# End-of-kernel schedule: one row block of the last unit finished in two halves, one by vector-engine transposes and one by tensor-engine turns and direct row matmuls

A Trainium2 kernel in Tile, reviewed for correctness before it was run.

## The reference

~~~python
import numpy as np
import jax
import jax.numpy as jnp
def _softmax(x, axis=-1):
    return jax.nn.softmax(x, axis=axis)
def _gelu(x):
    return jax.nn.gelu(x, approximate=True)
def _silu(x):
    return jax.nn.silu(x)
def _sigmoid(x):
    return jax.nn.sigmoid(x)
def _layernorm(x, axis=-1, eps=1e-05):
    m = jnp.mean(x, axis=axis, keepdims=True)
    v = jnp.var(x, axis=axis, keepdims=True)
    return (x - m) / jnp.sqrt(v + eps)
def _scatter_add(tgt, idx, src, axis=0):
    return tgt.at[idx].add(src)
def _segment_sum(src, seg, n):
    return jax.ops.segment_sum(src, seg, n)
kernel_name = 'mk_cond_resid_d1_seqx_r4_d36b50'
def setup_inputs(seed: int=0):
    np.random.seed(seed)
    _w = jnp.asarray
    def _rec_inputs():
        import jax
        import jax.numpy as jnp
        _rk = jax.random.key(seed)
        x = -0.0005207 + 1.001 * jax.random.normal(jax.random.fold_in(_rk, 1), (8, 512, 256), jnp.float32)
        _lenS = 512 - jax.random.randint(jax.random.fold_in(_rk, 7), (8,), 0, max(1, 512 // 4) + 1, jnp.int32)
        _lenS2 = 512 - jax.random.randint(jax.random.fold_in(_rk, 8), (8,), 0, max(1, 512 // 4) + 1, jnp.int32)
        fside_Bx8_0 = jax.random.uniform(jax.random.fold_in(_rk, 11), (8, 8), jnp.float32, 0.0, 0.556406)
        condB_sharedgateprob = jax.random.uniform(jax.random.fold_in(_rk, 12), (8,), jnp.float32, 0.0, 0.794948)
        return (x, fside_Bx8_0, condB_sharedgateprob)
    x, fside_Bx8_0, condB_sharedgateprob = _rec_inputs()
    def _L0_cond_setup():
        import jax, jax.numpy as jnp
        import numpy as np
        E, B, S, D, F = (8, 2, 256, 256, 1024)
        key = jax.random.key(seed)
        ks = jax.random.split(key, 9)
        sc_d = 1.0 / np.sqrt(D)
        sc_f = 1.0 / np.sqrt(F)
        hidden_states = jax.random.normal(ks[0], (B, S, D), dtype=jnp.float32)
        gating_probs = jax.nn.softmax(jax.random.normal(ks[1], (B, E), dtype=jnp.float32), axis=-1)
        shared_gate_prob = jax.nn.sigmoid(jax.random.normal(ks[2], (B, 1), dtype=jnp.float32))
        Wg = jax.random.normal(ks[3], (E, D, F), dtype=jnp.float32) * sc_d
        Wu = jax.random.normal(ks[4], (E, D, F), dtype=jnp.float32) * sc_d
        Wd = jax.random.normal(ks[5], (E, F, D), dtype=jnp.float32) * sc_f
        Sg = jax.random.normal(ks[6], (D, F), dtype=jnp.float32) * sc_d
        Su = jax.random.normal(ks[7], (D, F), dtype=jnp.float32) * sc_d
        Sd = jax.random.normal(ks[8], (F, D), dtype=jnp.float32) * sc_f
        return {'hidden_states': hidden_states, 'gating_probs': gating_probs, 'shared_gate_prob': shared_gate_prob, 'Wg': Wg, 'Wu': Wu, 'Wd': Wd, 'Sg': Sg, 'Su': Su, 'Sd': Sd}
    _L0_cond_all = _L0_cond_setup()
    _L0_cond_in = {k: v for k, v in _L0_cond_all.items() if k in ('Wg', 'Wu', 'Wd', 'Sg', 'Su', 'Sd')}
    del _L0_cond_all
    return {'x': x, 'fside_Bx8_0': fside_Bx8_0, 'condB_sharedgateprob': condB_sharedgateprob, 'L0_cond_Wg': _L0_cond_in['Wg'], 'L0_cond_Wu': _L0_cond_in['Wu'], 'L0_cond_Wd': _L0_cond_in['Wd'], 'L0_cond_Sg': _L0_cond_in['Sg'], 'L0_cond_Su': _L0_cond_in['Su'], 'L0_cond_Sd': _L0_cond_in['Sd']}
def reference(x, fside_Bx8_0, condB_sharedgateprob, L0_cond_Wg, L0_cond_Wu, L0_cond_Wd, L0_cond_Sg, L0_cond_Su, L0_cond_Sd):
    import jax
    import jax.numpy as jnp
    def _L0_cond_ref(hidden_states, gating_probs, shared_gate_prob, Wg, Wu, Wd, Sg, Su, Sd):
        import jax, jax.numpy as jnp
        import numpy as np
        E, B, S, D, F = (8, 2, 256, 256, 1024)
        h = hidden_states
        g = jnp.einsum('bsd,edf->ebsf', h, Wg)
        u = jnp.einsum('bsd,edf->ebsf', h, Wu)
        expert_outs = jnp.einsum('ebsf,efd->ebsd', jax.nn.silu(g) * u, Wd)
        expert_output = jnp.einsum('be,ebsd->bsd', gating_probs, expert_outs)
        shared = jnp.einsum('bsf,fd->bsd', jax.nn.silu(h @ Sg) * (h @ Su), Sd)
        sg = shared_gate_prob[:, :, None]
        return (1.0 - sg) * expert_output + sg * shared
    x = x + _L0_cond_ref(x, fside_Bx8_0, condB_sharedgateprob[:, None], L0_cond_Wg, L0_cond_Wu, L0_cond_Wd, L0_cond_Sg, L0_cond_Su, L0_cond_Sd)
    return x
~~~

## The kernel before

This version passed the check below.

Parts that the change does not touch are left out, as marked.

~~~python
from contextlib import ExitStack
import concourse.bass as bass
import concourse.tile as tile
from concourse import mybir
from concourse.bass import ts
from concourse.masks import make_identity
from concourse._compat import with_exitstack
F32 = mybir.dt.float32
AF = mybir.ActivationFunctionType
ALU = mybir.AluOpType
PSUM = bass.MemoryType.PSUM
@with_exitstack
def kernel_body(
    ctx: ExitStack,
    tc: tile.TileContext,
    x: bass.AP,
    gates: bass.AP,
    shared_gate: bass.AP,
    Wg: bass.AP,
    Wu: bass.AP,
    Wd: bass.AP,
    Sg: bass.AP,
# ... lines 23 to 25 left out
):
    nc = tc.nc
    B, S, D = x.shape
    E, _, F = Wg.shape
    P = 128
    NT = S // P
    NE = E + 1
    NI = 4
    GRP = F // (NI * P)
    NH = B // NI
    CI = (0.0, 1.0, -1.0, 2.0)
    PAIRS = ((1, 0), (0, 2), (3, 0), (1, 2), (3, 1), (3, 2))
    STARRED = 3
    OWN = (0, 1, 2, 3)
    const = ctx.enter_context(tc.tile_pool(name="const", bufs=1))
    wpool = ctx.enter_context(tc.tile_pool(name="w", bufs=5))
    atpool = ctx.enter_context(tc.tile_pool(name="at", bufs=3))
    upool = ctx.enter_context(tc.tile_pool(name="u", bufs=3))
    xpool = ctx.enter_context(tc.tile_pool(name="xp", bufs=4))
    vpool = ctx.enter_context(tc.tile_pool(name="v", bufs=3))
    bpool = ctx.enter_context(tc.tile_pool(name="b", bufs=2))
    ppool = ctx.enter_context(tc.tile_pool(name="p", bufs=6))
    ddpool = ctx.enter_context(tc.tile_pool(name="dd", bufs=8))
    hpool = ctx.enter_context(tc.tile_pool(name="h", bufs=11))
    sumpool = ctx.enter_context(tc.tile_pool(name="sum", bufs=8))
    tpool = ctx.enter_context(tc.tile_pool(name="t", bufs=2))
    apool = ctx.enter_context(tc.tile_pool(name="ap", bufs=1))
    zpool = ctx.enter_context(tc.tile_pool(name="z", bufs=6))
    spool = ctx.enter_context(tc.tile_pool(name="s", bufs=4))
    dpool = ctx.enter_context(tc.tile_pool(name="d", bufs=2))
    iopool = ctx.enter_context(tc.tile_pool(name="io", bufs=2))
    dram = ctx.enter_context(
        tc.tile_pool(name="dram", bufs=1, space=bass.MemoryType.DRAM)
    )
    ps_g = ctx.enter_context(tc.tile_pool(name="ps_g", bufs=3, space=PSUM))
    ps_o = ctx.enter_context(tc.tile_pool(name="ps_o", bufs=1, space=PSUM))
    ident = const.tile([P, P], F32, name="ident")
# ... lines 63 to 67 left out
    coef = const.tile([P, NE, B], F32, name="coef")
    NG = B * E + B
    NB = -(-NG // 32)
    gates_in = zpool.tile([P, 4, NB * 32], F32, tag="z", name="gates_in")
    gall = const.tile([P, NB * 32], F32, name="gall")
# ... lines 73 to 90 left out
    def make_coef():
        rest = const.tile([P, B], F32, name="rest")
# ... lines 93 to 102 left out
    def new_po(name, turns=False):
# ... lines 104 to 108 left out
        return ps_o.tile([P, S], F32, tag=f"po{k}", name=name), k
# ... lines 110 to 114 left out
    def load_rows(pool, tag, b, first=False):
        rows = []
        for c in range(2):
            t = pool.tile([P, 2, D], F32, tag=tag, name=f"xin{b}_{c}")
# ... lines 119 to 137 left out
    def first_products(u, rows, spare):
        xt = xhub[0, 0] = xpool.tile([P, 2, S], F32, tag="x", name="x0_0")
# ... lines 140 to 144 left out
        for m in range(2):
            u.bank[0, 0, m] = new_bank(u, m, "c00")
        def half(t, c):
            return t.rearrange("d (l t h) -> d l t h", l=4, h=32)[:, :, 2 * c : 2 * c + 2]
        def bring(c, k):
# ... lines 150 to 168 left out
    def turn_x(h, rows):
        for i in range(1, NI):
            xt = xpool.tile([P, 2, S], F32, tag="x", name=f"x{h}_{i}")
# ... lines 172 to 182 left out
            for n_, k in enumerate((1, 0)):
# ... lines 184 to 186 left out
                else:
                    ve.scalar_tensor_tensor(
                        xt[:, 0], xt[:, 1], -CI[i], pt, ALU.mult, ALU.add
                    )
                if n_ == 1:
                    xhub[h, i] = xt
                yield
    def prepare(h):
        def tile_of(name):
            return iopool.tile([P, 2, S], F32, tag="io", name=f"{name}{h}")
        for i in range(NI):
            to = xdram[h, i] = dram.tile([P, 2, S], F32, tag=f"xd{h}_{i}", name=f"xd{h}_{i}")
            rows = [
                zpool.tile([P, S], F32, tag="z", name=f"xin{i}_{k}_{h}") for k in range(2)
            ]
            load_turned(rows, NI * h + i)
            yield
            yield
            both = tile_of(f"xt{i}_")
            for k in (1, 0):
                ve.transpose(both[:, k], rows[k])
                if k == 0 and CI[i] != 0.0:
                    ve.scalar_tensor_tensor(
                        both[:, 0], both[:, 1], -CI[i], both[:, 0], ALU.mult, ALU.add
                    )
                yield
            yield
            for k in (1, 0):
                nc.sync.dma_start(to[:, k], both[:, k])
            yield
        for p, (i, j) in enumerate(PAIRS):
            d = CI[i] - CI[j]
            to = dram.tile([P, 3, S], F32, tag=f"xs{h}_{p}", name=f"xs{h}_{p}")
            at = {}
            for n in (i, j):
                at[n] = tile_of(f"f{p}_{n}_")
                nc.sync.dma_start(at[n], xdram[h, n])
            yield
            yield
            v, B_i, B_j = at[i][:, 0], at[i][:, 1], at[j][:, 1]
            gp.tensor_tensor(v, v, at[j][:, 0], ALU.subtract)
            if d != 1.0:
                gp.tensor_scalar(v, v, 1.0 / d, 0.0, ALU.mult, ALU.add)
            yield
            gp.tensor_tensor(B_j, v, B_j, ALU.add)
            yield
            gp.tensor_tensor(B_i, v, B_i, ALU.add)
            yield
            yield
            yield
            for k, made in enumerate((v, B_j, B_i)):
                nc.sync.dma_start(to[:, k], made)
            scratch[h, p] = to
            yield
    def load_x(h, i):
        xhub[h, i] = xpool.tile([P, 2, S], F32, tag="x", name=f"x{h}_{i}")
        nc.sync.dma_start(xhub[h, i], xdram[h, i])
    def x_difference(u, p):
        i, j = PAIRS[p]
        v = vpool.tile([P, S], F32, tag="v", name=f"v{u.name}_{p}")
        if (u.h, p) not in scratch:
            d = CI[i] - CI[j]
            made = ve.tensor_sub(v, xhub[u.h, i][:, 0], xhub[u.h, j][:, 0])
            if p >= 2:
                tc.keep_in_program_order(made)
            elif d != 1.0:
                nc.scalar.mul(v, v, 1.0 / d)
        else:
            nc.sync.dma_start(v, scratch[u.h, p][:, 0])
        u.V[p] = v
    def x_scaled(u, p):
# ... lines 258 to 260 left out
    def x_first_sum(u, p):
        b = u.VB[p] = bpool.tile([P, 2, S], F32, tag="b", name=f"b{u.name}_{p}")
        made = (gp if p == 4 else ve).tensor_tensor(
            b[:, 0], u.V[p], xhub[u.h, PAIRS[p][1]][:, 1], ALU.add
        )
        if p not in (0, 4):
            tc.keep_in_program_order(made)
    def x_sums(u, p):
        i, j = PAIRS[p]
        v = u.V[p]
        if (u.h, p) not in scratch:
            if p not in u.VB:
                x_first_sum(u, p)
            b = u.VB[p]
            made = (gp if p < 5 else ve).tensor_tensor(
                b[:, 1], v, xhub[u.h, i][:, 1], ALU.add
            )
            if p == 5:
                tc.keep_in_program_order(made)
            scratch[u.h, p] = dram.tile(
# ... lines 281 to 283 left out
        else:
            b = u.VB[p] = bpool.tile([P, 2, S], F32, tag="b", name=f"b{u.name}_{p}")
            nc.sync.dma_start(b, scratch[u.h, p][:, 1:3])
    def store_forms(u):
        for to, v, b in u.store:
            nc.sync.dma_start(to[:, 0], v)
            nc.sync.dma_start(to[:, 1:3], b)
        u.store = []
    ones = nc.const_aps.tensor(1.0, [P, S], mybir.dt.bfloat16)
    def fill(bank, n=S):
        nc.tensor.matmul(bank[:, 0:n], ones[:, 0:P], ones[:, 0:n], start=True, stop=True)
    def touch_banks():
        banks = [
            pool.tile([P, S], F32, tag=tag, name=f"touch{tag}{k}")
            for pool, tag, n in ((ps_g, "g0", 3), (ps_g, "g1", 3))
            for k in range(n)
        ]
        warm = const.tile([P, 1], F32, name="warm")
# ... lines 302 to 307 left out
    units = []
    for h in range(NH):
        for e in range(NE):
            for g in range(GRP):
# ... lines 312 to 316 left out
                u.raw, u.at, u.U, u.W, u.V, u.VB = {}, {}, {}, {}, {}, {}
                u.Ps, u.Ds, u.f, u.bank, u.h_ = {}, {}, {}, {}, {}
                u.sg, u.rows, u.cols, u.X, u.store = {}, {}, {}, {}, []
                u.sums = []
                u.ad, u.Ud, u.Wd = {}, {}, {}
                units.append(u)
    def load_w(u, i, queues=(nc.sync, nc.sync)):
        if i not in u.raw:
            u.raw[i] = wpool.tile([P, 2, 2, P], F32, tag="w", name=f"w{u.name}_{i}")
        t = u.raw[i]
        for m, queue in enumerate(queues):
            queue.dma_start(
                t[:, m],
                weights(u.e)[m][:, ts(NI * u.g + i, P)].rearrange(
                    "(k p) f -> p k f", p=P
                ),
            )
    def doubles(u, i):
        u.at[i] = atpool.tile([P, 2, P], F32, tag="at", name=f"at{u.name}_{i}")
        tc.keep_in_program_order(nc.scalar.mul(u.at[i], u.raw[i][:, :, 0], CI[i]))
        u.a2 = dpool.tile([P, NI, P], F32, tag="a2", name=f"a2{u.name}", bufs=1)
        tc.keep_in_program_order(nc.scalar.mul(u.a2, u.raw_d[:, :, 0:P], 2.0))
    def make_at(u, i):
        raw = u.raw[i]
# ... lines 341 to 343 left out
        if i in u.at:
            gp.tensor_tensor(u.at[i], u.at[i], raw[:, :, 1], ALU.add)
            return
        t = atpool.tile([P, 2, P], F32, tag="at", name=f"at{u.name}_{i}")
        at_of(t, CI[i], raw[:, :, 0], raw[:, :, 1])
        u.at[i] = t
    def at_of(t, c, a, A):
        if c == -1.0:
            gp.tensor_tensor(t, A, a, ALU.subtract)
        else:
            gp.tensor_tensor(t, a, A, ALU.add)
            if c == 2.0:
                gp.tensor_tensor(t, t, a, ALU.add)
    def w_difference(u, p):
        i, j = PAIRS[p]
        U = upool.tile([P, 2, P], F32, tag="u", name=f"u{u.name}_{p}")
        gp.tensor_tensor(U, u.at[i], u.at[j], ALU.subtract)
        u.U[p] = U
    def w_sums(u, p):
        i, j = PAIRS[p]
        d = CI[i] - CI[j]
        W = bpool.tile([P, 2, 2, P], F32, tag="wb", name=f"wb{u.name}_{p}")
        a = [u.raw[k][:, :, 0] for k in (i, j)]
        if d != 1.0:
            for r in range(2):
                nc.scalar.mul(W[:, r], a[r], d)
                a[r] = W[:, r]
        gp.tensor_tensor(W[:, 0], u.U[p], a[0], ALU.subtract)
        gp.tensor_tensor(W[:, 1], a[1], u.U[p], ALU.subtract)
        u.W[p] = W
    def load_d(u):
        t = dpool.tile([P, NI, D], F32, tag="wd", name=f"wd{u.name}")
        r0 = NI * u.g * P
        nc.sync.dma_start(
            t, weights(u.e)[2][r0 : r0 + NI * P].rearrange("(c p) d -> p c d", p=P)
        )
        u.raw_d = t
    def make_ad(u):
        a, A = u.raw_d[:, :, 0:P], u.raw_d[:, :, P : 2 * P]
        t = dpool.tile([P, NI - 1, P], F32, tag="ad", name=f"ad{u.name}")
        if u.n == 0:
            u.a2 = dpool.tile([P, NI, P], F32, tag="a2", name=f"a2{u.name}", bufs=1)
        for i in range(NI):
            u.ad[i] = A[:, i]
            if CI[i] != 0.0:
                u.ad[i] = t[:, i - 1]
                if CI[i] == 2.0 and u.n:
                    gp.tensor_tensor(u.ad[i], u.a2[:, i], A[:, i], ALU.add)
                else:
                    at_of(u.ad[i], CI[i], a[:, i], A[:, i])
        if u.n == 0:
            nc.scalar.mul(u.a2, a, 2.0)
    def d_forms(u, p):
        i, j = PAIRS[p]
        lo, hi = min(i, j), max(i, j)
        U = upool.tile([P, P], F32, tag="ud", name=f"ud{u.name}_{p}", bufs=6)
        gp.tensor_tensor(U, u.ad[i], u.ad[j], ALU.subtract)
        W = upool.tile([P, 2, P], F32, tag="wd", name=f"wd{u.name}_{p}", bufs=6)
        at, d = U.unsqueeze(1).to_broadcast([P, 2, P]), CI[i] - CI[j]
        for c, a in ((2.0, u.a2), (1.0, u.raw_d)):
            if d >= c:
                gp.tensor_tensor(W, at, a[:, lo : hi + 1 : hi - lo, 0:P], ALU.subtract)
                at, d = W, d - c
        u.Ud[p] = U
        u.Wd[p] = {lo: W[:, 0], hi: W[:, 1]}
    def new_bank(u, m, name, spare=False):
        if spare and u.n == 0:
            turned[m] = False
            return ps_o.tile([P, S], F32, tag=f"po{m}", name=f"{name}{m}_{u.name}")
        return ps_g.tile([P, S], F32, tag=f"g{m}", name=f"{name}{m}_{u.name}")
    def finish(u, m, i, j, bank):
        if m == 0:
            s = spool.tile([P, S], F32, tag="sg", name=f"sg{i}{j}_{u.name}")
            nc.scalar.activation(s, bank, AF.Silu)
            u.sg[i, j] = s
        else:
            b = NI * u.h + j
            t = hpool.tile([P, S], F32, tag="h", name=f"h{i}{j}_{u.name}")
            ve.scalar_tensor_tensor(
                t, u.sg[i, j], coef[:, u.e, b : b + 1], bank, ALU.mult, ALU.mult
            )
            u.h_[i, j] = t
    def P_step(u, i, m):
        if (i, i, m) not in u.bank:
            bank = u.bank[i, i, m] = new_bank(u, m, f"c{i}{i}", i == 3)
            nc.tensor.matmul(
                bank, u.raw[i][:, m, 0], xhub[u.h, i][:, 0], start=True, stop=True
            )
        bank = u.bank[i, i, m]
        if i < 3:
            t = ppool.tile([P, S], F32, tag="p", name=f"P{i}{m}_{u.name}")
            nc.scalar.copy(t, bank)
            u.Ps[i, m] = t
        for p, (k, j) in enumerate(PAIRS):
            if max(k, j) == i:
                o = u.Ps[min(k, j), m]
                t = o
                if i < 3:
                    t = zpool.tile([P, S], F32, tag="z", name=f"f{k}{j}{m}_{u.name}")
# ... lines 443 to 447 left out
    def Q_step(u, i, m):
        bank = u.bank[i, i, m]
        nc.tensor.matmul(
            bank, u.at[i][:, m], xhub[u.h, i][:, 1],
            start=False, stop=True, skip_group_check=True,
        )
        t = ddpool.tile([P, S], F32, tag="dd", name=f"D{i}{m}_{u.name}")
# ... lines 455 to 458 left out
        finish(u, m, i, i, bank)
        if not ahead:
            nc.scalar.copy(t, bank)
    def seed(u, p, ms=(0, 1)):
# ... lines 463 to 466 left out
    def R1_step(u, p, m):
        i, j = PAIRS[p]
        bank = u.bank[j, i, m]
        nc.tensor.matmul(
            bank, u.U[p][:, m], u.V[p], start=False, stop=True, skip_group_check=True
        )
        if (u.n, p, m) != (0, 5, 1):
# ... lines 474 to 481 left out
    def R_step(u, p, m, r):
        i, j = PAIRS[p] if r == 0 else PAIRS[p][::-1]
        bank = u.bank[i, j, m]
        nc.tensor.matmul(
            bank, u.W[p][:, r, m], u.VB[p][:, r],
            start=False, stop=True, skip_group_check=True,
        )
        if r == 1:
            ve.tensor_add(bank, bank, u.Ds[j, m])
        finish(u, m, i, j, bank)
    def h_sums(u, p):
        i, j = PAIRS[p]
        if not starred(u, p):
            return
        u.X[p] = tpool.tile([P, S], F32, tag="t", name=f"X{p}_{u.name}")
        ve.tensor_sub(u.X[p], u.h_[j, i], u.h_[i, j])
        for k, l in ((i, j), (j, i)):
            for which, n in (("rows", k), ("cols", l)):
                u.sums.append((which, n, (k, l)))
    def add_sum(u):
        which, n, at = u.sums.pop(0)
        sums = getattr(u, which)
        first = n not in sums
        if first:
            sums[n] = sumpool.tile([P, S], F32, tag="sum", name=f"{which}{n}_{u.name}")
        gp.tensor_tensor(sums[n], u.h_[n, n] if first else sums[n], u.h_[at], ALU.add)
    def flush_sums(u, which, n):
        while any(w == which and k == n for w, k, _ in u.sums):
# ... lines 510 to 514 left out
    def ending(u):
        return u.closes and u.h + 1 == NH
    kept = {}
    def keep(u, acc, *keys):
        for key in keys:
            if key in acc:
                kept[key] = dram.tile(
                    [P, S], F32, tag=f"kept{key[0]}{key[1]}", name=f"kept{key[0]}{key[1]}"
                )
                nc.sync.dma_start(kept[key], acc[key])
    def down(u, acc):
        opened = u.closes and u.h + 1 < NH
        def tile_of(key):
            acc[key] = apool.tile(
                [P, S], F32, tag=f"acc{key[0]}{key[1]}", name=f"acc{key[0]}{key[1]}_{u.h}"
            )
            return acc[key]
        def put(key, bank, s, pinned=False):
            if key not in acc:
                if s == 1.0:
                    nc.scalar.copy(tile_of(key), bank)
                else:
                    nc.scalar.mul(tile_of(key), bank, s)
            elif s == 1.0:
                ve.tensor_add(acc[key], bank, acc[key])
            elif s == -1.0:
                ve.tensor_sub(acc[key], acc[key], bank)
            else:
                made = ve.scalar_tensor_tensor(
                    acc[key], bank, s, acc[key], ALU.mult, ALU.add
                )
                if pinned:
                    tc.keep_in_program_order(made)
        def seeded(key, w, b):
            po, k = new_po(f"{key[0]}{key[1]}_{u.name}")
            full = key in acc and not turned[k]
            turned[k] = False
            if full:
                nc.scalar.copy(po, acc[key])
            nc.tensor.matmul(
                po, w, b, start=not full, stop=True, skip_group_check=full
            )
            return po, full
# ... lines 558 to 564 left out
        def single(key, w, b):
            po, k = new_po(f"{key[0]}{key[1]}_{u.name}")
            turned[k] = False
            nc.tensor.matmul(po, w, b, start=True, stop=True)
            return po, k
        late = []
        def close_late(one=False):
            while late:
                p, i, d = late.pop(0)
                V = acc["V", p]
                if abs(d) == 1.0:
                    gp.tensor_tensor(
                        acc["b", i], acc["b", i], V, ALU.add if d > 0 else ALU.subtract
                    )
                else:
                    put(("b", i), V, 1.0 / d, True)
                    if one:
                        break
        def pair(p):
            i, j = PAIRS[p]
            d = CI[i] - CI[j]
            A, k = single(("r", p), u.Wd[p][i], u.h_[i, j])
            put(("B", j), A, 1.0)
            held[k] = True
            close_late()
            yield
            args = u.Wd[p][j], u.h_[j, i]
            if p in OWN and not closes(u, p):
                carried(("S", p), *args)
            else:
                if p in OWN:
                    o, full = seeded(("S", p), *args)
                    if not full:
                        ve.tensor_add(o, o, acc["S", p])
                else:
# ... lines 600 to 602 left out
            yield
            nc.tensor.matmul(
                A, u.Ud[p], u.X[p], start=False, stop=True, skip_group_check=True
            )
            put(("V", p), A, 1.0)
            if closes(u, p):
                late.extend(((p, i, d), (p, j, -d)))
            held[k] = False
            po_next[0] = 1 - k
            if opened:
# ... lines 613 to 618 left out
        done = {}
        for what in order:
            if isinstance(what, int):
                yield from pair(what)
                continue
            i = int(what[1])
            if what[0] == "p":
                close_late()
            if what[0] == "p":
                flush_sums(u, "rows", i)
                done[what] = carried(("b", i), u.raw_d[:, i, 0:P], u.rows[i])
            else:
                flush_sums(u, "cols", i)
                po, _ = single(("q", i), u.ad[i], u.cols[i])
                put(("B", i), po, 1.0)
                done[what] = po
                close_late(True)
            if opened:
                keep(u, acc, ("b" if what[0] == "p" else "B", i))
            if ending(u) and f"p{i}" in done and f"q{i}" in done:
                if CI[i] != 0.0:
                    put(("B", i), acc["b", i], -CI[i])
                for r in (0, 1):
                    ends[u.h, i, r] = acc["bB"[r], i]
            yield
    def turn_back(h, i, r):
        b = NI * h + i
        block = ends.pop((h, i, r))
        pt = ps_g.tile([P, S], F32, tag=f"g{r}", name=f"pto{b}_{r}")
        turn(pt, [block[:, ts(t, P)] for t in range(NT)])
        pt = pt.rearrange("p (t d) -> p t d", t=NT)
        part = whole_rows[i][:, :, ts(r, P)]
        ve.tensor_add(part, pt, part)
    def close_rows(h):
        pin = tc.keep_in_program_order
        def pair_of(name):
            return iopool.tile([P, 2, S], F32, tag="io", name=f"{name}_{h}")
        for i in range(NI):
            y = pair_of(f"y{i}")
            for r in range(2):
                nc.sync.dma_start(y[:, r], kept["bB"[r], i])
            for p, (k, j) in enumerate(PAIRS):
                if i not in (k, j):
                    continue
                s = (1.0 if i == k else -1.0) / (CI[k] - CI[j])
                vs = pair_of(f"vs{i}_{p}")
                nc.sync.dma_start(vs[:, 0], kept["V", p])
                if p in OWN:
                    nc.sync.dma_start(vs[:, 1], kept["S", p])
                yield
                if p in OWN:
# ... lines 670 to 674 left out
                pin(
                    ve.scalar_tensor_tensor(
                        y[:, 0], vs[:, 0], s, y[:, 0], ALU.mult, ALU.add
                    )
                )
                yield
            if CI[i] != 0.0:
                pin(
                    ve.scalar_tensor_tensor(
                        y[:, 1], y[:, 0], -CI[i], y[:, 1], ALU.mult, ALU.add
                    )
                )
# ... lines 687 to 691 left out
            xr = iopool.tile([P, S // 32, 2, 32], F32, tag="io", name=f"xr{h}_{i}")
            for q in range(4):
                nc.sync.dma_start(xr[ts(q, 32)], squares(x, NI * h + i, q))
            yield
            for r in range(2):
                pin(
                    ve.tensor_add(
                        xr[:, :, r], to[:, r].rearrange("p (c d) -> p c d", d=32), xr[:, :, r]
                    )
                )
                yield
            for q in range(4):
                nc.sync.dma_start(squares(out, NI * h + i, q), xr[ts(q, 32)])
    last_rows, whole_rows = {}, {}
    turned_x, cross_banks = {}, {}
    def load_x_again(h, i):
        xt = xpool.tile([P, 2, S], F32, tag="x", name=f"xr{h}_{i}")
        nc.sync.dma_start(xt, xdram[h, i])
        turned_x[i] = xt
    def add_x(h, i):
        lower, upper = (ends[h, i, r] for r in range(2))
        xt = turned_x.pop(i)
        gp.tensor_tensor(lower, lower, xt[:, 0], ALU.add)
        if CI[i] == 1.0:
            gp.tensor_tensor(lower, lower, xt[:, 1], ALU.add)
        elif CI[i] == -1.0:
            gp.tensor_tensor(lower, lower, xt[:, 1], ALU.subtract)
        elif CI[i] != 0.0:
            ve.scalar_tensor_tensor(lower, xt[:, 1], CI[i], lower, ALU.mult, ALU.add)
        gp.tensor_tensor(upper, upper, xt[:, 1], ALU.add)
    def cross(u, i, j, r, first):
        if first:
            cross_banks[r], n = new_po(f"cross{j}_{r}")
            turned[n] = False
        nc.tensor.matmul(
            cross_banks[r], u.raw_d[:, i, ts(r, P)], u.h_[i, j],
            start=first, stop=True, skip_group_check=True,
        )
        if not first:
            end = ends[u.h, j, r]
            ve.tensor_add(end, cross_banks[r], end)
    stored = []
    def after_store(store):
        if stored:
            tc.add_manual_dep(
                store.ins,
                stored[-1],
                mybir.DependencyInfo(
                    mybir.DependencyClass.NoSync, mybir.DependencyReason.DATA
                ),
                reason="stores in program order",
            )
        stored.append(store.ins.name)
    def square_back(h, i):
        to = xpool.tile([P, 2, S], F32, tag="x", name=f"tq{h}_{i}")
        at = out[NI * h + i].rearrange("(c r t) d -> r t c d", r=32, t=NT)
        for r in range(2):
            ve.transpose(to[:, r], ends.pop((h, i, r)))
            for q in range(4):
                store = (nc.scalar if i and q % 2 else nc.sync).dma_start(
                    at[:, :, :, ts(4 * r + q, 32)],
                    to[ts(q, 32), r].rearrange("r (t c d) -> r t c d", t=NT, d=32),
                )
                after_store(store)
    tails = {}
    def tail_banks(j, pools):
        tails[j] = [
            pool.tile([P, 2, D], F32, tag=tag, name=f"tail{j}_{c}")
            for c, (pool, tag) in enumerate(pools)
        ]
    def tail_part(j, t):
        if t == 3 and len(tails[j]) == 3:
            return tails[j][2][:, 0], True
        return tails[j][t // 2][:, t % 2], t % 2 == 0
    def tail(u, i, j, first):
        for t in range(NT):
            bank, opens = tail_part(j, t)
            nc.tensor.matmul(
                bank, u.h_[i, j][:, ts(t, P)], u.raw_d[:, i],
                start=first and opens, stop=True, skip_group_check=True,
            )
    def store_rows(j):
        b = NI * (NH - 1) + j
        for c, xr in enumerate(last_rows[j]):
            for t in (0, 1) if j == NI - 1 and c == 1 else (slice(0, 2),):
                if j in tails:
                    part = tails[j][c][:, t] if isinstance(t, slice) else tail_part(j, 2 * c + t)[0]
                    ve.tensor_add(xr[:, t], part, xr[:, t])
                at = out[b].rearrange("(p c t) d -> p c t d", c=2, t=2)[:, c]
                queue = nc.scalar if t == 1 else nc.sync
                after_store(queue.dma_start(at[:, t], xr[:, t]))
    HUB_STEPS = [
        (what[0], int(what[1]), int(what[2]))
        for what in "Q00 Q01 P10 P11 P20 P21 Q10 Q11 Q20 Q21 P30 P31 R00 Q30 R01 Q31".split()
    ]
    OPENING_STEPS = HUB_STEPS[:10] + [("P", 3, 0), ("R", 0, 0), ("P", 3, 1), ("R", 0, 1)]
    def gate_up(u, nxt):
# ... lines 789 to 804 left out
        for kind, i, m in HUB_STEPS if u.n else OPENING_STEPS:
# ... lines 806 to 809 left out
            if kind == "Q":
                Q_step(u, i, m)
            elif kind == "P":
                P_step(u, i, m)
                if u.n == 0 and (i, m) == (1, 1):
# ... lines 815 to 821 left out
            if u.n == 1 and step > 10:
                d_forms(u, step - 11)
            if step in (3, 5, 7, 9, 11, 13) and u.n > 1 and nxt is not None:
                d_forms(u, (step - 3) // 2)
            if step == 15 and nxt is None:
# ... lines 827 to 833 left out
        for p in range(len(PAIRS)):
            last = p + 1 == len(PAIRS)
            if p + 3 < len(PAIRS):
                (differences if u.n else lambda q: w_difference(u, q))(p + 3)
            if nxt is not None:
                if p >= 2:
                    load_w(nxt, p - 2)
                    if p < 5:
                        make_at(nxt, p - 2)
            store_forms(u)
            if p == 5 and nxt is not None:
                load_d(nxt)
            if not last and u.n:
                seed(u, p + 1)
            if u.n == 0 and p == 0:
                x_difference(u, 2)
            for m in range(2):
                if not last:
                    R1_step(u, p + 1, m)
                elif nxt is not None:
                    P_step(nxt, 0, m)
                if u.n == 0 and p == 0 and m == 0:
# ... lines 856 to 860 left out
                for r in range(2):
# ... lines 862 to 884 left out
                    if u.n == 0 and m == 1 and r == 0:
                        if p != 3:
                            store_forms(u)
                        if p in (1, 2, 4):
                            x_sums(u, p + 1)
                    if last and m == 1 and r == 1 and nxt is not None:
                        doubles(nxt, 3)
                    if m == 1 and r == 1:
                        h_sums(u, p)
                        if u.n == 0 and p + 2 < len(PAIRS):
                            w_sums(u, p + 2)
                            seed(u, p + 2, (1,))
                        elif p + 2 < len(PAIRS):
                            sums(p + 2)
                    yield
    HUB = "GGD" * 8
    BLOCK = "GGDGGDGGD"
    ORDER = HUB + BLOCK * 6
    FIRST = "TGGTGGTGG" + "G" * 16 + BLOCK * 5
    LAST = (
        HUB + BLOCK * 4 + "GDGDGDGDGDGD" + "GDGDAAAGYYZGGYYZGYYBBYYZXX" + "S"
    )
    ENDS = [(3, 0), (3, 1)]
    CROSS = [
        (i, j, r, (i, j) in ((2, 1), (1, 2)))
        for i, j in ((2, 1), (3, 1), (1, 2), (3, 2))
        for r in range(2)
    ]
    TAILS = [
        (1, 3, ((ps_g, "g0"), (ps_g, "g1"), (ps_g, "g0"))),
        (2, 3, None),
    ]
    ADDED = [1, 0, 2]
    SQUARES = [0, 1, 2]
    STORES = [3]
    TAKE = 22
    ends = {}
    AHEAD_AT = (8, 11, 14, 17, 20)
    CLOSE_AT = (3, 9, 15, 21, 27)
    HAND = {mybir.EngineType.PE, mybir.EngineType.Pool}
    by_hand = ExitStack()
    by_hand.enter_context(
        tc.manual_schedule(engines=HAND | {mybir.EngineType.Activation})
    )
    loaded = [load_rows(hpool, "h", 0, True)]
    load_rest(loaded[0], 0)
    load_w(units[0], 0, (nc.scalar, nc.sync))
    load_gates()
    spare = touch_banks()
    for i in range(1, NI):
        loaded.append(load_rows(hpool, "h", i))
        load_w(units[0], i)
# ... lines 937 to 941 left out
    make_coef()
    for i in range(NI):
        make_at(units[0], i)
    behind, acc, ahead, closing = iter(()), {}, prepare(1), close_rows(0)
    for u in units:
# ... lines 947 to 950 left out
        for what in FIRST if u.n == 0 else LAST if nxt is None else ORDER:
            if what == "G":
                if nG == TAKE:
                    for _ in behind:
                        pass
                    if u.opens:
                        acc = {}
                    behind = down(u, acc)
                if final and nxt is not None and nG in (18, 21, 24, 27):
                    load_x(u.h + 1, (nG - 18) // 3)
                if nxt is None and nG == 40:
                    for i in range(NI):
                        b = NI * u.h + i
                        if i < NI - 1:
                            load_x_again(u.h, i)
                            continue
                        both = iopool.tile([P, NT, D], F32, tag="io", name=f"xin{b}")
                        nc.sync.dma_start(both, x[b].rearrange("(p t) d -> p t d", t=NT))
                        whole_rows[i] = both
                        last_rows[i] = [both[:, 0:2], both[:, 2:4]]
                if nG > (TAKE if u.n else TAKE + 6) and nG % 2 == 0 or nxt is None:
                    for _ in range(2 if nxt is None else 1):
                        if u.sums:
                            add_sum(u)
                for _ in range(2 if u.n and units[u.n - 1].opens or nxt is None else 1):
                    if nG < TAKE and u.n and units[u.n - 1].sums:
                        add_sum(units[u.n - 1])
                next(g)
                nG += 1
                closes_here = u.h and u.n % (NE * GRP) >= 2 and nxt is not None
                if closes_here and nG - len(HUB_STEPS) in CLOSE_AT:
                    next(closing, None)
            elif what == "T":
                for _ in range(2):
                    next(turning, None)
            elif what == "B":
                turn_back(u.h, *ENDS.pop(0))
            elif what == "X":
                i, j, pools = TAILS.pop(0)
                if pools:
                    tail_banks(j, pools)
                tail(u, i, j, bool(pools))
            elif what == "Y":
                cross(u, *CROSS.pop(0))
            elif what == "A":
                add_x(u.h, ADDED.pop(0))
            elif what == "Z":
                square_back(u.h, SQUARES.pop(0))
            elif what == "S":
                store_rows(STORES.pop(0))
            else:
                next(behind, None)
                nD += 1
                if u.n >= 2 and nD in AHEAD_AT:
                    next(ahead, None)
        for _ in g:
            pass
        if u.closes:
            for _ in ahead:
                pass
        if u.n + 2 == len(units):
            for _ in closing:
                pass
        if u.n == 0:
            by_hand.close()
# ... lines 1016 to 1019 left out
_INS = [
# ... lines 1021 to 1030 left out
_OUTS = [((8, 512, 256), "float32")]
def kernel(**inputs):
# ... lines 1033 to 1036 left out
    from concourse.bass_utils import run_bass_kernel_spmd as _run
    nc = _bacc.Bacc("TRN2", target_bir_lowering=False, num_devices=1)
    arrays, args = {}, []
    for name in _INS:
        a = _np.ascontiguousarray(inputs[name])
        arrays[f"in_{name}_dram"] = a
        args.append(nc.dram_tensor(f"in_{name}_dram", a.shape, _mybir.dt.from_np(a.dtype), kind="ExternalInput").ap())
    for i, (shape, dtype) in enumerate(_OUTS):
        dt = _mybir.dt.from_np(_np.dtype(dtype))
        args.append(nc.dram_tensor(f"out_{i}_dram", shape, dt, kind="ExternalOutput").ap())
# ... lines 1047 to 1052 left out
~~~

## The change

The change splits the last unit's output block 2 (`PARTED = [2]`) into two column halves to shorten the end of the kernel. The lower half keeps the old path: cross matmuls in transposed form, then `square_back`. The upper half is turned back early on the tensor engine into row tiles that already hold `x`. Its remaining products are accumulated directly as rows in one PSUM bank by `half_tail`, and `store_half` adds and stores them. The lists that drive the final letters (`ENDS`, `CROSS`, `HALVES`, `STORES`) and the string `LAST` are rewritten to match.

~~~diff
--- before.py
+++ after.py
@@ -643,9 +643,13 @@
             yield
     def turn_back(h, i, r):
         b = NI * h + i
         block = ends.pop((h, i, r))
-        pt = ps_g.tile([P, S], F32, tag=f"g{r}", name=f"pto{b}_{r}")
+        if i in PARTED:
+            pt, n = new_po(f"pto{b}_{r}")
+            turned[n] = True
+        else:
+            pt = ps_g.tile([P, S], F32, tag=f"g{r}", name=f"pto{b}_{r}")
         turn(pt, [block[:, ts(t, P)] for t in range(NT)])
         pt = pt.rearrange("p (t d) -> p t d", t=NT)
         part = whole_rows[i][:, :, ts(r, P)]
         ve.tensor_add(part, pt, part)
@@ -708,18 +712,19 @@
         xt = xpool.tile([P, 2, S], F32, tag="x", name=f"xr{h}_{i}")
         nc.sync.dma_start(xt, xdram[h, i])
         turned_x[i] = xt
     def add_x(h, i):
-        lower, upper = (ends[h, i, r] for r in range(2))
+        lower, upper = ends[h, i, 0], ends[h, i, 1]
         xt = turned_x.pop(i)
         gp.tensor_tensor(lower, lower, xt[:, 0], ALU.add)
         if CI[i] == 1.0:
             gp.tensor_tensor(lower, lower, xt[:, 1], ALU.add)
         elif CI[i] == -1.0:
             gp.tensor_tensor(lower, lower, xt[:, 1], ALU.subtract)
         elif CI[i] != 0.0:
             ve.scalar_tensor_tensor(lower, xt[:, 1], CI[i], lower, ALU.mult, ALU.add)
-        gp.tensor_tensor(upper, upper, xt[:, 1], ALU.add)
+        if i not in PARTED:
+            gp.tensor_tensor(upper, upper, xt[:, 1], ALU.add)
     def cross(u, i, j, r, first):
         if first:
             cross_banks[r], n = new_po(f"cross{j}_{r}")
             turned[n] = False
@@ -744,9 +749,9 @@
         stored.append(store.ins.name)
     def square_back(h, i):
         to = xpool.tile([P, 2, S], F32, tag="x", name=f"tq{h}_{i}")
         at = out[NI * h + i].rearrange("(c r t) d -> r t c d", r=32, t=NT)
-        for r in range(2):
+        for r in range(1 if i in PARTED else 2):
             ve.transpose(to[:, r], ends.pop((h, i, r)))
             for q in range(4):
                 store = (nc.scalar if i and q % 2 else nc.sync).dma_start(
                     at[:, :, :, ts(4 * r + q, 32)],
@@ -769,8 +774,22 @@
             nc.tensor.matmul(
                 bank, u.h_[i, j][:, ts(t, P)], u.raw_d[:, i],
                 start=first and opens, stop=True, skip_group_check=True,
             )
+    half_banks = {}
+    def half_tail(u, i, j, first):
+        if first:
+            half_banks[j] = ps_g.tile([P, NT, P], F32, tag="g1", name=f"half{j}")
+        for t in range(NT):
+            nc.tensor.matmul(
+                half_banks[j][:, t], u.h_[i, j][:, ts(t, P)], u.raw_d[:, i, ts(1, P)],
+                start=first and t == 0, stop=True, skip_group_check=True,
+            )
+    def store_half(j):
+        part = whole_rows[j][:, :, ts(1, P)]
+        ve.tensor_add(part, half_banks[j], part)
+        at = out[NI * (NH - 1) + j].rearrange("(p t) d -> p t d", t=NT)
+        after_store(nc.sync.dma_start(at[:, :, ts(1, P)], part))
     def store_rows(j):
         b = NI * (NH - 1) + j
         for c, xr in enumerate(last_rows[j]):
             for t in (0, 1) if j == NI - 1 and c == 1 else (slice(0, 2),):
@@ -901,23 +920,22 @@
     BLOCK = "GGDGGDGGD"
     ORDER = HUB + BLOCK * 6
     FIRST = "TGGTGGTGG" + "G" * 16 + BLOCK * 5
     LAST = (
-        HUB + BLOCK * 4 + "GDGDGDGDGDGD" + "GDGDAAAGYYZGGYYZGYYBBYYZXX" + "S"
+        HUB + BLOCK * 4 + "GDGDGDGDGDGD" + "GDGDAAAGYYZGBGYYZGYHBBYHZSXXS"
     )
-    ENDS = [(3, 0), (3, 1)]
-    CROSS = [
-        (i, j, r, (i, j) in ((2, 1), (1, 2)))
-        for i, j in ((2, 1), (3, 1), (1, 2), (3, 2))
-        for r in range(2)
-    ]
+    PARTED = [2]
+    ENDS = [(2, 1), (3, 0), (3, 1)]
+    CROSS = [(2, 1, 0, True), (2, 1, 1, True), (3, 1, 0, False), (3, 1, 1, False)]
+    CROSS += [(1, 2, 0, True), (3, 2, 0, False)]
+    HALVES = [(1, 2, True), (3, 2, False)]
     TAILS = [
         (1, 3, ((ps_g, "g0"), (ps_g, "g1"), (ps_g, "g0"))),
         (2, 3, None),
     ]
     ADDED = [1, 0, 2]
     SQUARES = [0, 1, 2]
-    STORES = [3]
+    STORES = [2, 3]
     TAKE = 22
     ends = {}
     AHEAD_AT = (8, 11, 14, 17, 20)
     CLOSE_AT = (3, 9, 15, 21, 27)
@@ -962,13 +980,15 @@
                     for i in range(NI):
                         b = NI * u.h + i
                         if i < NI - 1:
                             load_x_again(u.h, i)
+                        if i < NI - 1 and i not in PARTED:
                             continue
                         both = iopool.tile([P, NT, D], F32, tag="io", name=f"xin{b}")
                         nc.sync.dma_start(both, x[b].rearrange("(p t) d -> p t d", t=NT))
                         whole_rows[i] = both
-                        last_rows[i] = [both[:, 0:2], both[:, 2:4]]
+                        if i not in PARTED:
+                            last_rows[i] = [both[:, 0:2], both[:, 2:4]]
                 if nG > (TAKE if u.n else TAKE + 6) and nG % 2 == 0 or nxt is None:
                     for _ in range(2 if nxt is None else 1):
                         if u.sums:
                             add_sum(u)
@@ -996,9 +1016,12 @@
                 add_x(u.h, ADDED.pop(0))
             elif what == "Z":
                 square_back(u.h, SQUARES.pop(0))
             elif what == "S":
-                store_rows(STORES.pop(0))
+                j = STORES.pop(0)
+                (store_half if j in PARTED else store_rows)(j)
+            elif what == "H":
+                half_tail(u, *HALVES.pop(0))
             else:
                 next(behind, None)
                 nD += 1
                 if u.n >= 2 and nD in AHEAD_AT:
~~~

## The check

The check is the build for the chip, then a run in the instruction-level simulator with its race detector on. The run must end, and the outputs must be finite and agree with the reference within bounds. The ways it can end:

A. it passes
B. a data race: two accesses to the same memory (SBUF, PSUM or DRAM) that nothing orders, a PSUM bank conflict among them
C. a semaphore race: a wait that different increments can meet, or an increment or clear that is not ordered with a wait and can change what the wait sees
D. deadlock or hang: instructions wait on each other for ever, whether the build finds the cycle, the simulator stops, or the run times out
E. NaN or inf turns up in an output or on the way
F. wrong values: finite, but they differ from the reference by more than the check allows
G. a read of memory that was never written or still holds another tile's data, or an access out of bounds
H. the build refuses the kernel: no space, an operand or instruction that the hardware rules do not allow, or a check of the builder such as low-precision accumulation
I. the chip stops the program with an error

## The review, before the run

The end of the kernel is a hand-written string. Each letter A, Z, B, H, X, S or Y of `LAST` pops one entry from a list while the program is traced, so the counts of these letters must match list lengths.

**Letters against lists.** The new ending is `"GDGDAAAGYYZGBGYYZGYHBBYYHZSXXS"`.
- A: 3 letters, `ADDED` has 3.
- Z: 3 letters, `SQUARES` has 3.
- B: 3 letters (one, then two), `ENDS` has 3.
- H: 2 letters, `HALVES` has 2.
- X: 2 letters, `TAILS` has 2.
- S: 2 letters, `STORES` has 2.
- G: 6 letters in this part, as before.
- Y: `GYYZ` gives 2, `GBGYYZ` gives 2, `GYH` gives 1 and `BBYYH` gives 2, so 7. `CROSS` starts with four entries and `CROSS += [(1, 2, 0, True), (3, 2, 0, False)]` adds two, so 6.

The old string had 8 Y letters and `CROSS` had 8 entries, so the old version balanced. The change removed two entries, (1,2,1) and (3,2,1), which `half_tail` now covers. Only one Y was replaced: `YY` before `BB` became `YH`, but `YY` after `BB` became `YYH`.

Walking the pops: the first pair takes (2,1,0) and (2,1,1), and the second takes (3,1,0) and (3,1,1). The single Y takes (1,2,0), and the first Y after `BB` takes (3,2,0). The next Y runs `cross(u, *CROSS.pop(0))` on an empty list, which is an IndexError. The loop over `what` has no guard, every letter of `LAST` is visited when `nxt is None`, and no shown line refills `CROSS`. Tracing stops before scheduling.

**Slots of the po banks.** `turn_back(2, 1)` now calls `new_po` between the opening crosses of block 1 and their closing matmuls. Both `cross_banks` are then live, and each po tag has one slot. The transposes into `pto` must wait until (3,1,r) and its vector add release the bank, although the code writes the turn first. Manual scheduling was closed after unit 0, and the (3,1) matmuls do not read `pto`, so the scheduler can move them ahead. If the tensor engine were pinned here, this would be a cycle. It is the second-weakest place.

**`half_tail` accumulation.** The tile `[P, NT, P]` is 512 fp32 per partition, exactly one bank. `start=first and t == 0` clears the bank's written bits once. The other three parts open by overwriting clear bits, and (3,2) then adds. That agrees with the Trainium skill's PSUM page on a `first_mm` matmul clearing the whole bank in the written quadrants. The `BB` turns between the two H letters take their own g0 and g1 slots, with three per tag.

**Row layout.** Column `t*128 + p` stands for row `p*NT + t` in `square_back`, `turn_back` and `half_tail` alike. `whole_rows[2]` is loaded with `"(p t) d -> p t d"`, so the halves agree.

**Residual.** `add_x` skips the upper sum for block 2, because `whole_rows[2]` already carries `x`. It is added once.

**`ends`.** B pops (2,1) after `add_x`, and `square_back` then loops over r = 0 only. No key is popped twice.

**io slots.** Two row tiles, for blocks 2 and 3, fill `bufs=2`. `prepare` and `close_rows` are drained earlier.

**Stores.** `square_back` writes columns 0–127 of block 2 and `store_half` writes 128–255, so they are disjoint.

**Numerics.** The products are the same and in fp32; only the order of summation changes.

The least trusted place is the letter string against `CROSS`: seven pops from six entries. An exception while the program is built belongs with a build that does not produce a kernel.

Chances: A 2%, B 1%, C 0.5%, D 3%, E 0.5%, F 1%, G 1%, H 90.5%, I 0.5%.

Forecast: H

## The result

The version deadlocked.

~~~text
DeadlockException: Deadlock detected!
Tile pto6_1_17421 (needed by I-17422, InstMatmult from kernel.py::112) is waiting for a slot of tag 'po1' of pool 'ps_o' (bufs=1); all of that tag's slots are held by cross1_0_17406.
If the tiles on a line above must be live at the same time, raise bufs= for their tag or give some of them another tag.
  line 1070, in kernel: with _tile.TileContext(nc) as tc:
~~~

## The repair

A later version passed the same check. Against the failing version:

~~~diff
--- before.py
+++ after.py
@@ -915,19 +915,19 @@
                             seed(u, p + 2, (1,))
                         elif p + 2 < len(PAIRS):
                             sums(p + 2)
                     yield
     HUB = "GGD" * 8
     BLOCK = "GGDGGDGGD"
     ORDER = HUB + BLOCK * 6
     FIRST = "TGGTGGTGG" + "G" * 16 + BLOCK * 5
     LAST = (
-        HUB + BLOCK * 4 + "GDGDGDGDGDGD" + "GDGDAAAGYYZGBGYYZGYHBBYHZSXXS"
+        HUB + BLOCK * 4 + "GDGDGDGDGDGD" + "GDGDAAAGBGYYZGYYZGYHBBYHZSXXS"
     )
     PARTED = [2]
     ENDS = [(2, 1), (3, 0), (3, 1)]
     CROSS = [(2, 1, 0, True), (2, 1, 1, True), (3, 1, 0, False), (3, 1, 1, False)]
     CROSS += [(1, 2, 0, True), (3, 2, 0, False)]
     HALVES = [(1, 2, True), (3, 2, False)]
     TAILS = [
         (1, 3, ((ps_g, "g0"), (ps_g, "g1"), (ps_g, "g0"))),
         (2, 3, None),
~~~

## Why

The deadlock is over PSUM slots, between the first `turn_back` and the open cross banks of block 1.

**Who holds.** The first Y of the ending pops `(2, 1, 0, True)`. With `first` true, `cross` runs `cross_banks[r], n = new_po(f"cross{j}_{r}")`, so the tile is `cross1_0`. The second Y opens `cross1_1`. Neither bank is finished there. The closing entries `(3, 1, 0, False)` and `(3, 1, 1, False)` still have to add a matmul, and `ve.tensor_add(end, cross_banks[r], end)` reads the bank last.

**Who waits.** The removed line of the repair prints the ending as `"GDGDAAAGYYZGBGYYZGYHBBYHZSXXS"`. In code order it gives opening YY, Z, G, B, G, closing YY. The B pops `(2, 1)` from `ENDS`. Here h is 1 and `b = NI * h + i` is 6, so the tile is `pto6_1`. Block 2 is in `PARTED`, so the changed branch takes `pt, n = new_po(f"pto{b}_{r}")`, a third bank from `ps_o`.

**The arithmetic.** `ps_o` has `bufs=1` and two tags, `po0` and `po1`. Two crosses are live, so no slot is free. The tool names the pair: `pto6_1_17421` waits for `po1`, held by `cross1_0_17406`.

**The cycle.** In code order the holder comes first, then the waiter, then the matmul that lets the holder go. The turn's matmul (I-17422) cannot start until `cross1_0` is released. That needs the `(3, 1, 0)` matmul and its vector add. If the tensor engine keeps program order, that matmul stands behind I-17422, and neither can move.

The shown lines open manual scheduling for `HAND | {mybir.EngineType.Activation}` and close it after unit 0. No shown line holds the tensor engine to program order in the last unit; lines 1016 to 1019, right after the close, are left out. The shown code gives the closing matmul no need of `pto6_1`, so a free scheduler could have run it first. The deadlock therefore points to a fixed order. That step is inferred.

The version before did not meet this. Its `turn_back` took `ps_g` tiles, and block 2's crosses opened only after block 1's had closed.

**The repair.** Only the string changes, to `"GDGDAAAGBGYYZGYYZGYHBBYHZSXXS"`. B now stands before the opening YY. `pto6_1` takes a po slot, is turned, and is read by `ve.tensor_add(part, pt, part)`, all ahead of both crosses in code order. The cross that reuses its slot then waits only on earlier work. Between the opening and closing YY there is now only Z and G, and neither B nor H.

The earlier place is legal for the data. `ends[1, 2, 1]` gets no more additions, because `add_x` skips the upper half of block 2 and the entries `(1, 2, 1)` and `(3, 2, 1)` are gone from `CROSS`. The repair cures the order; no check is relaxed. The opening YY and first Z also slip by one G; that follows from the swap and is not a separate cure.

The message's advice to raise `bufs=` has no room here. `touch_banks` lists three slots each for `g0` and `g1`, and `po0` and `po1` add one each. Each is a 2 KiB bank, so all 8 are used. Leaving this turn on a `ps_g` tile, as before, might also avoid the cycle; not run.

Lines 104 to 108 of `new_po` are left out, so that it picked `po1` is read from the message.

## On a chip

No program came out of the build, so nothing reached a chip. By the code, the same tensor-engine order with a real wait for the bank would hang, since the increment it needs comes only after a matmul queued behind the wait; the Trainium skill's page on debugging hangs lists an unsatisfiable set of semaphore waits as a cause. This was not run.

## The review in hindsight

The forecast of H rested on a misread string. The review quoted the ending with `BBYYHZSXXS` and counted seven Y letters against six `CROSS` entries. The version that ran has `BBYHZSXXS`, as the repair's removed line prints it, so the counts are 2 + 2 + 1 + 1 = 6 and they balance. Copying the string letter by letter would have shown it. The run also got as far as slot allocation, so tracing did not stop on an empty list.

The review did name the real fault, under "Slots of the po banks": both `cross_banks` live, one slot per tag, and `pto` taken between their opening and closing. It even wrote, "If the tensor engine were pinned here, this would be a cycle." It set this aside with "Manual scheduling was closed after unit 0" and gave D 3%.

That step took `by_hand.close()` as the end of all pinning. The lines after it are left out, so the review could not see whether pinning was opened again. But the shown code keeps `HAND` (PE and Pool) as a set apart from Activation, which suggests those two engines might stay under manual order. The question deserved to remain open, with far more weight on D.

## What to carry to other kernels

When a tile is moved to another PSUM pool, list in code order every tile of that tag that is open at its first write, with the instruction that releases each. If no slot of the tag is free and every one of those releases needs an instruction that stands behind the new tile's first write on the same engine, and that engine is kept in program order, the build deadlocks, however free the data is. Do not count on reordering to save such a placement, least of all where no visible line shows that the engine is not pinned. When a schedule is a string of letters, copy it letter by letter before counting.
